# A change to a kernel

A Trainium2 kernel in raw Bass. Each change is traced through the code before it is run; then its result is given, and at the end why.

## The inputs

From the reference program:

~~~python
kernel_name = 'mk_early_fusion_d2_tok_img1024_r4_4190af'
~~~

The reference program's inputs, by name, type and shape:

~~~text
x: float32 [16, 3, 96, 96]
txt: float32 [16, 77, 256]
L0_tok_W: float32 [768, 256]
L0_tok_b: float32 [256]
L0_tok_cls_token: float32 [1, 1, 256]
L0_attn_Wqkv: float32 [256, 768]
L0_attn_bqkv: float32 [768]
L0_attn_Wproj: float32 [256, 256]
L0_attn_bproj: float32 [256]
L0_ffn_W1: float32 [8, 256, 1024]
L0_ffn_b1: float32 [8, 1024]
L0_ffn_W2: float32 [8, 1024, 256]
L0_ffn_b2: float32 [8, 256]
L0_ffn_Wr: float32 [256, 8]
L0_ffn_br: float32 [8]
L1_attn_qkv_w: float32 [256, 256]
L1_attn_temp: float32 [16, 1]
L1_attn_out_w: float32 [256, 256]
L1_attn_out_b: float32 [256]
L1_ffn_weight: float32 [256, 256]
L1_ffn_bias: float32 [256]
L1_ffn_so_conv_w: float32 [64, 4]
L1_ffn_so_conv_b: float32 [64]
L1_ffn_so_gamma: float32 [64]
L1_ffn_so_beta: float32 [64]
L1_ffn_so_lin_w: float32 [256, 64]
L1_ffn_so_lin_b: float32 [256]
L1_ffn_si_conv_w: float32 [64, 4]
L1_ffn_si_conv_b: float32 [64]
L1_ffn_si_gamma: float32 [64]
L1_ffn_si_beta: float32 [64]
L1_ffn_si_lin_w: float32 [256, 64]
L1_ffn_si_lin_b: float32 [256]
~~~

## The kernel

This version passes the check below. Parts that the changes do not touch are left out, as marked.

~~~python
from contextlib import ExitStack
import concourse.bass as bass
from concourse import mybir
F32 = mybir.dt.float32
BF16 = mybir.dt.bfloat16
ALU = mybir.AluOpType
ACT = mybir.ActivationFunctionType
AX = mybir.AxisListType
B = 16
T = 114
NP = 36
C = 256
KT = C // 128
PK = 768 // 128
GB = 4
G = B // GB
GT = GB * T
NH, HD = 16, 16
HQ = 4
NQ = NH // HQ
E = 8
HID = 1024
HT = HID // 128
EPS = 1e-5
TOPK = 32
NEG = -1.0e30
def early_fusion(nc: bass.Bass, patches, h_base, tok_w, wkv, wq, bkv, bq, wproj, bproj, mask4, ident,
                 w1, b1, w2, b2, wr, br, tssa_w, temp, head_of, head_to, out_w, out_b,
                 conv_col, conv_mask, conv_b, gamma, beta, lin_w, lin_b, ffn_w, ffn_bias, out):
    with ExitStack() as ctx:
        def sb(name, shape, dt=F32):
            return ctx.enter_context(nc.sbuf_tensor(name, shape, dt))
        def sem(name):
            return ctx.enter_context(nc.semaphore(name))
        bank = [ctx.enter_context(nc.psum_tensor(f"bank{i}", [128, 512], F32)) for i in range(8)]
        H = sb("h", [T, B, C])
        ID = sb("identity", [128, 128])
        EP = sb("eps", [128, 1])
        ONE = sb("ones_row", [1, 128])
        XN = sb("x_normed", [T, GB, C])
        XT = sb("x_normed_T", [128, KT, GT])
        ST = sb("ln_stats", [T, B, 6])
        MV = sb("ln_mean_var", [T, B, 2])
        SD = sb("ln_std", [T, B])
        RS = sb("ln_rstd", [T, B])
        h_loaded = sem("h_loaded")
# ... lines 47 to 62 left out
        with ExitStack() as p1:
            PT = p1.enter_context(nc.sbuf_tensor("patches_T", [128, GB // 2, PK, 128], F32))
            TW = p1.enter_context(nc.sbuf_tensor("tok_w", [128, PK, C], F32))
# ... lines 66 to 116 left out
        with ExitStack() as p2:
            def psb(name, shape, dt=F32):
                return p2.enter_context(nc.sbuf_tensor(name, shape, dt))
            WKV = psb("wkv", [128, KT, NH * 32])
            WQ = psb("wq", [128, KT, NH * 32])
            BKV = psb("bkv", [128, NH])
            BQ = psb("bq", [128, NH])
            WP = psb("wproj", [128, KT, C])
            BP = psb("bproj", [T, C])
            MF = psb("mask4_f", [T, GT])
            MK = psb("mask4", [T, GT], BF16)
            IB = psb("identity_bf", [128, 128], BF16)
            KV = psb("kv_T", [128, T * NH])
            Q = psb("q_T", [128, T * NH])
            VS = psb("v_rows", [T, NH, GB, 32])
            PR = psb("probs", [T, 2, GB, GT])
            PTR = psb("probs_T", [T, 2, GB, GT])
            MX = psb("row_max", [T, GB, HQ])
            YT = psb("y_T", [128, 2, GT])
            RD = psb("row_sum_recip", [T, HQ, GB])
            YN = psb("y_normed", [T, GB, C])
            YNT = psb("y_normed_T", [128, KT, GT])
# ... lines 139 to 145 left out
            y_in_psum, yT_ready, yrow_in_psum, y_normed, rd_made = (sem(n) for n in ("y_psum", "yT", "yrow_psum", "y_normed", "rd_made"))
# ... lines 147 to 344 left out
        with ExitStack() as p3:
            def psb(name, shape, dt=F32):
                return p3.enter_context(nc.sbuf_tensor(name, shape, dt))
            X2T = psb("moe_x_T", [128, KT, B * T])
            WG = psb("expert_weight", [T, E, B])
            W1 = psb("w1", [128, 2, KT, HID])
            W2 = psb("w2", [128, 2, HT, C])
            B1 = psb("b1", [128, 2, HT])
            WR = psb("wr", [128, KT, E])
            BR = psb("br", [E, 1])
            B2 = psb("b2", [E, C])
            LT = psb("logits_T", [E, GT])
            LG = psb("logits", [T, GB, E])
            M8 = psb("logits_sorted", [T, GB, E])
            KEEP = psb("kept", [T, GB, E])
            EX = psb("gate_exp", [T, GB, E])
            SM = psb("gate_sum", [T, GB])
            GT8 = psb("gates", [T, GB, E])
            GTT = psb("gates_T", [E, GT])
            HB = psb("hidden", [128, 4, GT])
            ld, wld = sem("router_loaded"), [sem(f"experts_loaded{i}") for i in range(2)]
            xn_ready, xnT_in_psum, xnT_ready = sem("m_xn"), sem("m_xnT_psum"), sem("m_xnT")
            lT_in_psum, lT_ready, l_in_psum = sem("lT_psum"), sem("lT"), sem("l_psum")
            gate, gate_exp, gT_in_psum, gT_ready = sem("gate"), sem("gate_exp_made"), sem("gT_psum"), sem("gT")
            bias_in_psum, bias_added = sem("b2_psum"), sem("b2_added")
            hid_in_psum, hid_ready, y_in_psum, y_added = (sem(n) for n in ("hid_psum", "hid", "moe_y_psum", "moe_added"))
            st_made = sem("m_stats_made")
            on_vector, on_scalar = finish_norm("ln2")
# ... lines 373 to 378 left out
            with nc.Block() as block:
                @block.sync
                def _(sp):
                    for dst, src in ((WR, wr), (BR, br), (B2, b2)):
                        sp.dma_start(dst[:], src).then_inc(ld, 16)
                    load_expert(sp, 0, 0)
                    load_expert(sp, 1, 1)
                @block.scalar
                def _(act):
                    on_scalar(act)
                    act.wait_ge(ld, 48)
                    with act.Fori(0, G) as g:
                        for k in range(KT):
                            act.wait_ge(xnT_in_psum, g * KT + k + 1)
                            act.activation(X2T[:, k, bass.ds(g * GT, GT)], bank[4 + k][:, 0:GT], ACT.Copy).then_inc(xnT_ready, 1)
                        act.wait_ge(lT_in_psum, g + 1)
                        act.activation(LT[:], bank[0][0:E, 0:GT], ACT.Identity, bias=BR[:]).then_inc(lT_ready, 1)
                        act.wait_ge(gate, g * 7 + 3)
                        act.activation(EX[:], EX[:], ACT.Exp).then_inc(gate_exp, 1)
                        act.wait_ge(gT_in_psum, g + 1)
                        act.activation(GTT[:], bank[2][0:E, 0:GT], ACT.Copy).then_inc(gT_ready, 1)
                @block.vector
                def _(dve):
                    on_vector(dve)
                    dve.sem_inc(bias_added, GB)
                    with dve.Fori(0, G) as g:
                        normalise(dve, g, xn_ready)
                        dve.wait_ge(l_in_psum, g + 1)
                        dve.tensor_copy(LG[:], bank[1][0:T, 0:GB * E].rearrange("p (b e) -> p b e", e=E)).then_inc(gate, 1)
                        after(dve, gate, g * 7 + 1)
                        for b in range(GB):
                            ins = dve.max(M8[:, b, :], LG[:, b, :])
                        ins.then_inc(gate, 1)
                        dve.wait_ge(gate, g * 7 + 2)
                        dve.tensor_tensor(KEEP[:], LG[:], M8[:, :, 1:2].to_broadcast([T, GB, E]), ALU.is_ge)
                        dve.tensor_tensor(EX[:], LG[:], M8[:, :, 0:1].to_broadcast([T, GB, E]), ALU.subtract).then_inc(gate, 1)
                        dve.wait_ge(gate_exp, g + 1)
                        dve.tensor_tensor(EX[:], EX[:], KEEP[:], ALU.mult).then_inc(gate, 1)
                        dve.wait_ge(gate, g * 7 + 4)
                        dve.tensor_reduce(SM[:], EX[:], AX.X, ALU.add).then_inc(gate, 1)
                        dve.wait_ge(gate, g * 7 + 5)
                        dve.reciprocal(SM[:], SM[:]).then_inc(gate, 1)
                        dve.wait_ge(gate, g * 7 + 6)
                        dve.tensor_tensor(WG[:, :, bass.ds(g * GB, GB)].rearrange("p e b -> p b e"), EX[:],
                                          SM[:].rearrange("p (b a) -> p b a", a=1).to_broadcast([T, GB, E]), ALU.mult)
                        dve.tensor_tensor(GT8[:], EX[:],
                                          SM[:].rearrange("p (b a) -> p b a", a=1).to_broadcast([T, GB, E]), ALU.mult).then_inc(gate, 1)
                        for j in range(GB):
                            b = g * GB + j
                            dve.wait_ge(bias_in_psum, g * GB + j + 1)
                            dve.tensor_tensor(row(H, b), bank[3 + 4 * (j % 2)][0:T, 0:C], row(H, b), ALU.add).then_inc(bias_added, 1)
                    dve.wait_ge(gate, 7 * G)
                    dve.wait_ge(bias_added, B + GB)
                @block.tensor
                def _(pe):
                    pe.wait_ge(ld, 48)
                    with pe.Fori(0, G) as g:
                        pe.wait_ge(xn_ready, g * GB + GB)
                        for k in range(KT):
                            for b in range(GB):
                                mm = pe.transpose(bank[4 + k][:, b * T:b * T + T], XN[:, b, k * 128:k * 128 + 128], ID[0:T, 0:T])
                            mm.then_inc(xnT_in_psum, 1)
                        pe.wait_ge(xnT_ready, g * KT + KT)
                        for k in range(KT):
                            mm = pe.matmul(bank[0][0:E, 0:GT], WR[:, k, :], X2T[:, k, bass.ds(g * GT, GT)], start=k == 0, stop=k == KT - 1)
                        mm.then_inc(lT_in_psum, 1)
                        after(pe, lT_ready, g + 1)
                        for b in range(GB):
                            mm = pe.transpose(bank[1][0:T, b * E:b * E + E], LT[:, b * T:b * T + T], ID[0:E, 0:E])
                        mm.then_inc(l_in_psum, 1)
                        pe.wait_ge(gate, g * 7 + 7)
                        for b in range(GB):
                            mm = pe.transpose(bank[2][0:E, b * T:b * T + T], GT8[:, b, :], ID[0:T, 0:T])
                        mm.then_inc(gT_in_psum, 1)
                        pe.wait_ge(gT_ready, g + 1)
                        for b in range(GB):
                            pe.wait_ge(bias_added, g * GB + b + GB - 1)
                            pe.matmul(bank[3 + 4 * (b % 2)][0:T, 0:C], GTT[:, b * T:b * T + T], B2[:, :], start=True, stop=True).then_inc(bias_in_psum, 1)
            with nc.Block() as block:
                @block.sync
                def _(sp):
                    with sp.Fori(1, E // 2) as p:
                        for s in range(2):
                            sp.wait_ge(y_in_psum, p * (2 * G * GB) + (s - 1) * G * GB)
                            load_expert(sp, p * 2 + s, s)
                @block.scalar
                def _(act):
                    act.sem_inc(hid_ready, 2)
                    with act.Fori(0, E // 2) as p:
                        for s in range(2):
                            with act.Fori(0, G) as g:
                                act.wait_ge(wld[s], p * 48 + 48)
                                u = p * (2 * G) + g + s * G
                                for i in range(HT):
                                    act.wait_ge(hid_in_psum, u * HT + i + 1)
                                    act.activation(HB[:, i % 4, :], bank[4 + i % 2][:, 0:GT], ACT.Gelu, bias=B1[:, s, i:i + 1]).then_inc(hid_ready, 1)
                @block.vector
                def _(dve):
                    dve.sem_inc(y_added, GB)
                    with dve.Fori(0, E // 2) as p:
                        for s in range(2):
                            with dve.Fori(0, G) as g:
                                u = p * (2 * G) + g + s * G
                                for j in range(GB):
                                    b = g * GB + j
                                    dve.wait_ge(y_in_psum, u * GB + j + 1)
                                    wge = WG[:, bass.ds(p * 2 + s, 1), bass.ds(b, 1)].rearrange("p a c -> p (a c)")
                                    dve.scalar_tensor_tensor(out=row(H, b), in0=bank[j][0:T, 0:C], scalar=wge,
                                                             in1=row(H, b), op0=ALU.mult, op1=ALU.add).then_inc(y_added, 1)
                    dve.wait_ge(y_added, E * B + GB)
                    for b in range(B):
                        dve.bn_stats(ST[:, b, :], H[:, b, :]).then_inc(st_made, 1)
                    dve.wait_ge(st_made, B)
                @block.tensor
                def _(pe):
                    with pe.Fori(0, E // 2) as p:
                        for s in range(2):
                            with pe.Fori(0, G) as g:
                                pe.wait_ge(wld[s], p * 48 + 48)
                                u = p * (2 * G) + g + s * G
                                def hidden(i):
                                    pe.wait_ge(hid_ready, u * HT + i + 1)
                                    for k in range(KT):
                                        mm = pe.matmul(bank[4 + i % 2][:, 0:GT], W1[:, s, k, i * 128:i * 128 + 128],
                                                       X2T[:, k, bass.ds(g * GT, GT)], start=k == 0, stop=k == KT - 1)
                                    mm.then_inc(hid_in_psum, 1)
                                hidden(0)
                                for i in range(HT):
                                    if i + 1 < HT:
                                        hidden(i + 1)
                                    pe.wait_ge(hid_ready, u * HT + i + 3)
                                    if i == 0:
                                        pe.wait_ge(y_added, u * GB + GB)
                                    for b in range(GB):
                                        mm = pe.matmul(bank[b][0:T, 0:C], HB[:, i % 4, b * T:b * T + T], W2[:, s, i, :],
                                                       start=i == 0, stop=i == HT - 1)
                                        if i == HT - 1:
                                            mm.then_inc(y_in_psum, 1)
        with ExitStack() as p4:
            def psb(name, shape, dt=F32):
                return p4.enter_context(nc.sbuf_tensor(name, shape, dt))
            AW = psb("tssa_w", [128, KT, C])
            OW = psb("out_w", [128, KT, C])
            OB = psb("out_b", [T, C])
            TM = psb("temp", [T, NH])
            HO = psb("head_of", [128, KT, NH])
            HTO = psb("head_to", [NH, KT, 128])
            WT = psb("w_T", [128, KT, GT])
            WSQ = psb("w_sq_T", [128, KT, GT])
            NS = psb("norm_sq", [128, KT, GB])
            RI = psb("head_of_scaled", [128, KT, GB, NH])
            SC = psb("tssa_score", [T, GB, NH])
            SX = psb("tssa_max", [T, GB])
            PI = psb("pi", [T, GB, NH])
            PIT = psb("pi_T", [NH, GT])
            AA = psb("pi_w_sq", [128, KT, GT])
            DOT = psb("dots", [128, KT, GB])
            SP_ = psb("pi_sum", [128, KT, GB])
            OT = psb("tssa_out_T", [128, KT, GT])
# ... lines 538 to 543 left out
            NC_ = 18
# ... lines 545 to 665 left out
        with ExitStack() as p5:
            def psb(name, shape, dt=F32):
                return p5.enter_context(nc.sbuf_tensor(name, shape, dt))
            CC = psb("conv_col", [128, KT, 2])
            CM = psb("conv_mask", [128, KT, 64])
            CWT = psb("conv_w", [128, KT, 128])
            CB = psb("conv_b", [128, 1])
            GA = psb("gamma", [128, 1])
            BE = psb("beta", [128, 1])
            LW = psb("lin_w", [128, C])
            LB = psb("lin_b", [1, 2 * C])
            FW = psb("ffn_w", [128, KT, C])
            FB = psb("ffn_bias", [T, C])
            XC = psb("gate_pre", [128, B * T])
            XA = psb("gate_act", [128, B * T])
            FU = psb("full", [T, B, C])
            X4 = psb("x_kept", [T, B, C])
            CST = psb("bn_stats", [128, G, 6])
            CMV = psb("bn_mean_var", [128, 2])
            CS = psb("bn_scale_bias", [128, 4])
# ... lines 686 to 764 left out
            NB = 2
            XAB = psb("gate_act_step", [128, NB, T])
            M8 = psb("top8", [T, NB, 2, 8])
            NM = psb("neg_max", [T, NB, 2])
            EE = psb("score_exp", [T, NB, 2, C])
            E8 = psb("top8_exp", [T, NB, 2, 8])
            REM = psb("score_rest", [T, NB, 2, C])
            SS = psb("score_sum", [T, NB, 2])
            XS = psb("x_sparse", [T, NB, C])
            OS = psb("out_sparse", [T, NB, C])
            XST = psb("x_sparse_T", [128, NB, KT, T])
            OO = psb("out_tile", [T, NB, C])
            xab, l_in_psum, m8, ee, top, xs_ready, xsT_in_psum, xsT, in_psum, oo, stored = (
                sem(n) for n in ("xab", "ffn_l_psum", "m8", "ee", "topk", "xs", "xsT_psum", "xsT", "in_psum", "oo", "stored"))
            NT = 10 * NB
# ... lines 780 to 879 left out
def _layout(i):
# ... lines 881 to 900 left out
    o["bkv"] = np.tile(np.concatenate([bb[1], bb[2]], -1).T, (GB, 1))
    o["bq"] = np.tile(np.concatenate([bb[0], np.zeros_like(bb[0])], -1).T, (GB, 1))
    o["wproj"] = kt(a["L0_attn_Wproj"])
    rep = lambda v: np.tile(v.reshape(1, -1), (T, 1))
    o["bproj"] = rep(a["L0_attn_bproj"])
    m = np.where(np.arange(T)[None, :] <= np.arange(T)[:, None], 0.0, NEG)
    o["mask4"] = np.tile(m, (1, HQ)).astype(f)
# ... lines 908 to 914 left out
    o["tssa_w"] = kt(a["L1_attn_qkv_w"].T)
# ... lines 916 to 931 left out
def kernel(**inputs):
# ... lines 933 to 937 left out
    args = {k: nc.dram_tensor(f"in_{k}", v.shape, _mybir.dt.from_np(v.dtype), kind="ExternalInput").ap() for k, v in arrays.items()}
    args["out"] = nc.dram_tensor("out", (B, T, C), F32, kind="ExternalOutput").ap()
# ... lines 940 to 943 left out
~~~

## The check

Each version is built for the chip and then run in the instruction-level simulator with its race detector on. The run must end, and the outputs must be finite and agree with the reference within bounds. A version can fail by a data race, a semaphore race, a deadlock, NaN or inf, wrong values, a read of memory that it has not written, or a refusal by the build. The simulator fills memory that was never written with NaN and refuses most reads of bytes that still belong to an earlier tile.

## Change 1, to the kernel above

~~~diff
--- before.py
+++ after.py
@@ -24,8 +24,15 @@
 EPS = 1e-5
 TOPK = 32
 NEG = -1.0e30
+I32 = mybir.dt.int32
+NBLK = -(-B * T // 128)
+ROW = C + E
+RAT = [0]
+for _w in (128, NBLK + 1, 1, 1, 1, E * B, E * B, T):
+    RAT.append(RAT[-1] + _w)
+RCOLS = RAT[-1]
 def early_fusion(nc: bass.Bass, patches, h_base, tok_w, wkv, wq, bkv, bq, wproj, bproj, mask4, ident,
-                 w1, b1, w2, b2, wr, br, tssa_w, temp, head_of, head_to, out_w, out_b,
+                 w1, b1, w2, b2, wr, br, route_consts, tssa_w, temp, head_of, head_to, out_w, out_b,
                  conv_col, conv_mask, conv_b, gamma, beta, lin_w, lin_b, ffn_w, ffn_bias, out):
     with ExitStack() as ctx:
         def sb(name, shape, dt=F32):
@@ -33,6 +40,8 @@
         def sem(name):
             return ctx.enter_context(nc.semaphore(name))
         bank = [ctx.enter_context(nc.psum_tensor(f"bank{i}", [128, 512], F32)) for i in range(8)]
+        x_rows = nc.dram_tensor("x_rows", (B * T + 128, ROW), F32, kind="Internal").ap()
+        h_rows = nc.dram_tensor("h_rows", (B * T + 128, C), F32, kind="Internal").ap()
         H = sb("h", [T, B, C])
         ID = sb("identity", [128, 128])
         EP = sb("eps", [128, 1])
@@ -345,175 +354,331 @@
         with ExitStack() as p3:
             def psb(name, shape, dt=F32):
                 return p3.enter_context(nc.sbuf_tensor(name, shape, dt))
-            X2T = psb("moe_x_T", [128, KT, B * T])
-            WG = psb("expert_weight", [T, E, B])
+            XG = psb("moe_rows", [T, B, ROW])
+            KEEPB = psb("kept_bf", [T, E, B], BF16)
             W1 = psb("w1", [128, 2, KT, HID])
             W2 = psb("w2", [128, 2, HT, C])
             B1 = psb("b1", [128, 2, HT])
-            WR = psb("wr", [128, KT, E])
-            BR = psb("br", [E, 1])
-            B2 = psb("b2", [E, C])
-            LT = psb("logits_T", [E, GT])
-            LG = psb("logits", [T, GB, E])
-            M8 = psb("logits_sorted", [T, GB, E])
-            KEEP = psb("kept", [T, GB, E])
-            EX = psb("gate_exp", [T, GB, E])
-            SM = psb("gate_sum", [T, GB])
-            GT8 = psb("gates", [T, GB, E])
-            GTT = psb("gates_T", [E, GT])
-            HB = psb("hidden", [128, 4, GT])
-            ld, wld = sem("router_loaded"), [sem(f"experts_loaded{i}") for i in range(2)]
-            xn_ready, xnT_in_psum, xnT_ready = sem("m_xn"), sem("m_xnT_psum"), sem("m_xnT")
-            lT_in_psum, lT_ready, l_in_psum = sem("lT_psum"), sem("lT"), sem("l_psum")
-            gate, gate_exp, gT_in_psum, gT_ready = sem("gate"), sem("gate_exp_made"), sem("gT_psum"), sem("gT")
-            bias_in_psum, bias_added = sem("b2_psum"), sem("b2_added")
-            hid_in_psum, hid_ready, y_in_psum, y_added = (sem(n) for n in ("hid_psum", "hid", "moe_y_psum", "moe_added"))
-            st_made = sem("m_stats_made")
-            on_vector, on_scalar = finish_norm("ln2")
+            RC = psb("route_consts", [128, RCOLS])
+            IDX = psb("token_of_slot", [128, E, NBLK], I32)
+            TB = psb("expert_counts", [1, 3 * E], I32)
+            iota1, thr, pidx, pad, negpad, bidx, reset, tri = (RC[:, a:b] for a, b in zip(RAT[:-1], RAT[1:]))
+            wld = [sem(f"experts_loaded{i}") for i in range(2)]
             def load_expert(sp, e, s):
                 for dst, src in ((W1[:, s], w1), (W2[:, s], w2), (B1[:, s], b1)):
                     src = src[e] if isinstance(e, int) else src[bass.ds(e, 1)]
                     if not isinstance(e, int):
                         src = src.rearrange("a p k n -> (a p) k n") if len(src.shape) == 4 else src.rearrange("a p k -> (a p) k")
                     sp.dma_start(dst, src).then_inc(wld[s], 16)
-            with nc.Block() as block:
-                @block.sync
-                def _(sp):
-                    for dst, src in ((WR, wr), (BR, br), (B2, b2)):
-                        sp.dma_start(dst[:], src).then_inc(ld, 16)
-                    load_expert(sp, 0, 0)
-                    load_expert(sp, 1, 1)
-                @block.scalar
-                def _(act):
-                    on_scalar(act)
-                    act.wait_ge(ld, 48)
-                    with act.Fori(0, G) as g:
-                        for k in range(KT):
-                            act.wait_ge(xnT_in_psum, g * KT + k + 1)
-                            act.activation(X2T[:, k, bass.ds(g * GT, GT)], bank[4 + k][:, 0:GT], ACT.Copy).then_inc(xnT_ready, 1)
-                        act.wait_ge(lT_in_psum, g + 1)
-                        act.activation(LT[:], bank[0][0:E, 0:GT], ACT.Identity, bias=BR[:]).then_inc(lT_ready, 1)
-                        act.wait_ge(gate, g * 7 + 3)
-                        act.activation(EX[:], EX[:], ACT.Exp).then_inc(gate_exp, 1)
-                        act.wait_ge(gT_in_psum, g + 1)
-                        act.activation(GTT[:], bank[2][0:E, 0:GT], ACT.Copy).then_inc(gT_ready, 1)
-                @block.vector
-                def _(dve):
-                    on_vector(dve)
-                    dve.sem_inc(bias_added, GB)
-                    with dve.Fori(0, G) as g:
-                        normalise(dve, g, xn_ready)
-                        dve.wait_ge(l_in_psum, g + 1)
-                        dve.tensor_copy(LG[:], bank[1][0:T, 0:GB * E].rearrange("p (b e) -> p b e", e=E)).then_inc(gate, 1)
-                        after(dve, gate, g * 7 + 1)
-                        for b in range(GB):
-                            ins = dve.max(M8[:, b, :], LG[:, b, :])
-                        ins.then_inc(gate, 1)
-                        dve.wait_ge(gate, g * 7 + 2)
-                        dve.tensor_tensor(KEEP[:], LG[:], M8[:, :, 1:2].to_broadcast([T, GB, E]), ALU.is_ge)
-                        dve.tensor_tensor(EX[:], LG[:], M8[:, :, 0:1].to_broadcast([T, GB, E]), ALU.subtract).then_inc(gate, 1)
-                        dve.wait_ge(gate_exp, g + 1)
-                        dve.tensor_tensor(EX[:], EX[:], KEEP[:], ALU.mult).then_inc(gate, 1)
-                        dve.wait_ge(gate, g * 7 + 4)
-                        dve.tensor_reduce(SM[:], EX[:], AX.X, ALU.add).then_inc(gate, 1)
-                        dve.wait_ge(gate, g * 7 + 5)
-                        dve.reciprocal(SM[:], SM[:]).then_inc(gate, 1)
-                        dve.wait_ge(gate, g * 7 + 6)
-                        dve.tensor_tensor(WG[:, :, bass.ds(g * GB, GB)].rearrange("p e b -> p b e"), EX[:],
-                                          SM[:].rearrange("p (b a) -> p b a", a=1).to_broadcast([T, GB, E]), ALU.mult)
-                        dve.tensor_tensor(GT8[:], EX[:],
-                                          SM[:].rearrange("p (b a) -> p b a", a=1).to_broadcast([T, GB, E]), ALU.mult).then_inc(gate, 1)
-                        for j in range(GB):
-                            b = g * GB + j
-                            dve.wait_ge(bias_in_psum, g * GB + j + 1)
-                            dve.tensor_tensor(row(H, b), bank[3 + 4 * (j % 2)][0:T, 0:C], row(H, b), ALU.add).then_inc(bias_added, 1)
-                    dve.wait_ge(gate, 7 * G)
-                    dve.wait_ge(bias_added, B + GB)
-                @block.tensor
-                def _(pe):
-                    pe.wait_ge(ld, 48)
-                    with pe.Fori(0, G) as g:
-                        pe.wait_ge(xn_ready, g * GB + GB)
-                        for k in range(KT):
+            with ExitStack() as p3a:
+                def psb(name, shape, dt=F32):
+                    return p3a.enter_context(nc.sbuf_tensor(name, shape, dt))
+                WR = psb("wr", [128, KT, E])
+                BR = psb("br", [E, 1])
+                B2 = psb("b2", [E, C])
+                LT = psb("logits_T", [E, GT])
+                LG = psb("logits", [T, GB, E])
+                M8 = psb("logits_sorted", [T, GB, E])
+                KEEP = psb("kept", [T, GB, E])
+                EX = psb("gate_exp", [T, GB, E])
+                SM = psb("gate_sum", [T, GB])
+                GT8 = psb("gates", [T, GB, E])
+                GTT = psb("gates_T", [E, GT])
+                ZR = psb("zero_rows", [128, ROW])
+                ld = sem("router_loaded")
+                xn_ready, xnT_in_psum, xnT_ready = sem("m_xn"), sem("m_xnT_psum"), sem("m_xnT")
+                lT_in_psum, lT_ready, l_in_psum = sem("lT_psum"), sem("lT"), sem("l_psum")
+                gate, gate_exp, gT_in_psum, gT_ready = sem("gate"), sem("gate_exp_made"), sem("gT_psum"), sem("gT")
+                bias_in_psum, bias_added = sem("b2_psum"), sem("b2_added")
+                x_copied, zeros_set, rows_stored = sem("x_copied"), sem("zeros_set"), sem("rows_stored")
+                on_vector, on_scalar = finish_norm("ln2")
+                with nc.Block() as block:
+                    @block.sync
+                    def _(sp):
+                        for dst, src in ((WR, wr), (BR, br), (B2, b2), (RC, route_consts)):
+                            sp.dma_start(dst[:], src).then_inc(ld, 16)
+                        load_expert(sp, 0, 0)
+                        load_expert(sp, 1, 1)
+                        sp.wait_ge(zeros_set, 1)
+                        sp.dma_start(x_rows[B * T:, :], ZR[:]).then_inc(rows_stored, 16)
+                        sp.dma_start(h_rows[B * T:, :], ZR[:, 0:C]).then_inc(rows_stored, 16)
+                        with sp.Fori(0, G) as g:
+                            four = bass.ds(g * GB, GB)
+                            sp.wait_ge(x_copied, g + 1)
+                            sp.wait_ge(gate, g * 7 + 7)
+                            sp.dma_start(x_rows[0:B * T, :].rearrange("(b t) c -> t b c", t=T)[:, four, :], XG[:, four, :]).then_inc(rows_stored, 16)
+                            sp.wait_ge(bias_added, g * GB + 2 * GB)
+                            sp.dma_start(h_rows[0:B * T, :].rearrange("(b t) c -> t b c", t=T)[:, four, :], H[:, four, :]).then_inc(rows_stored, 16)
+                        sp.wait_ge(rows_stored, 16 * (2 + 2 * G))
+                    @block.gpsimd
+                    def _(pool):
+                        pool.memset(ZR[:], 0.0).then_inc(zeros_set, 1)
+                        with pool.Fori(0, G) as g:
+                            after(pool, xn_ready, g * GB + GB)
+                            pool.tensor_copy(XG[:, bass.ds(g * GB, GB), 0:C], XN[:]).then_inc(x_copied, 1)
+                    @block.scalar
+                    def _(act):
+                        on_scalar(act)
+                        act.wait_ge(ld, 64)
+                        with act.Fori(0, G) as g:
+                            for k in range(KT):
+                                act.wait_ge(xnT_in_psum, g * KT + k + 1)
+                                act.activation(XT[:, k, :], bank[4 + k][:, 0:GT], ACT.Copy).then_inc(xnT_ready, 1)
+                            act.wait_ge(lT_in_psum, g + 1)
+                            act.activation(LT[:], bank[0][0:E, 0:GT], ACT.Identity, bias=BR[:]).then_inc(lT_ready, 1)
+                            act.wait_ge(gate, g * 7 + 3)
+                            act.activation(EX[:], EX[:], ACT.Exp).then_inc(gate_exp, 1)
+                            act.wait_ge(gT_in_psum, g + 1)
+                            act.activation(GTT[:], bank[2][0:E, 0:GT], ACT.Copy).then_inc(gT_ready, 1)
+                    @block.vector
+                    def _(dve):
+                        on_vector(dve)
+                        dve.sem_inc(bias_added, GB)
+                        with dve.Fori(0, G) as g:
+                            four = bass.ds(g * GB, GB)
+                            normalise(dve, g, xn_ready)
+                            dve.wait_ge(l_in_psum, g + 1)
+                            dve.tensor_copy(LG[:], bank[1][0:T, 0:GB * E].rearrange("p (b e) -> p b e", e=E)).then_inc(gate, 1)
+                            after(dve, gate, g * 7 + 1)
                             for b in range(GB):
-                                mm = pe.transpose(bank[4 + k][:, b * T:b * T + T], XN[:, b, k * 128:k * 128 + 128], ID[0:T, 0:T])
-                            mm.then_inc(xnT_in_psum, 1)
-                        pe.wait_ge(xnT_ready, g * KT + KT)
-                        for k in range(KT):
-                            mm = pe.matmul(bank[0][0:E, 0:GT], WR[:, k, :], X2T[:, k, bass.ds(g * GT, GT)], start=k == 0, stop=k == KT - 1)
-                        mm.then_inc(lT_in_psum, 1)
-                        after(pe, lT_ready, g + 1)
-                        for b in range(GB):
-                            mm = pe.transpose(bank[1][0:T, b * E:b * E + E], LT[:, b * T:b * T + T], ID[0:E, 0:E])
-                        mm.then_inc(l_in_psum, 1)
-                        pe.wait_ge(gate, g * 7 + 7)
-                        for b in range(GB):
-                            mm = pe.transpose(bank[2][0:E, b * T:b * T + T], GT8[:, b, :], ID[0:T, 0:T])
-                        mm.then_inc(gT_in_psum, 1)
-                        pe.wait_ge(gT_ready, g + 1)
-                        for b in range(GB):
-                            pe.wait_ge(bias_added, g * GB + b + GB - 1)
-                            pe.matmul(bank[3 + 4 * (b % 2)][0:T, 0:C], GTT[:, b * T:b * T + T], B2[:, :], start=True, stop=True).then_inc(bias_in_psum, 1)
-            with nc.Block() as block:
-                @block.sync
-                def _(sp):
-                    with sp.Fori(1, E // 2) as p:
+                                ins = dve.max(M8[:, b, :], LG[:, b, :])
+                            ins.then_inc(gate, 1)
+                            dve.wait_ge(gate, g * 7 + 2)
+                            second = M8[:, :, 1:2].to_broadcast([T, GB, E])
+                            dve.tensor_tensor(KEEPB[:, :, four].rearrange("p e b -> p b e"), LG[:], second, ALU.is_ge)
+                            dve.tensor_tensor(KEEP[:], LG[:], second, ALU.is_ge)
+                            dve.tensor_tensor(EX[:], LG[:], M8[:, :, 0:1].to_broadcast([T, GB, E]), ALU.subtract).then_inc(gate, 1)
+                            dve.wait_ge(gate_exp, g + 1)
+                            dve.tensor_tensor(EX[:], EX[:], KEEP[:], ALU.mult).then_inc(gate, 1)
+                            dve.wait_ge(gate, g * 7 + 4)
+                            dve.tensor_reduce(SM[:], EX[:], AX.X, ALU.add).then_inc(gate, 1)
+                            dve.wait_ge(gate, g * 7 + 5)
+                            dve.reciprocal(SM[:], SM[:]).then_inc(gate, 1)
+                            dve.wait_ge(gate, g * 7 + 6)
+                            inv = SM[:].rearrange("p (b a) -> p b a", a=1).to_broadcast([T, GB, E])
+                            dve.tensor_tensor(XG[:, four, C:C + E], EX[:], inv, ALU.mult)
+                            dve.tensor_tensor(GT8[:], EX[:], inv, ALU.mult).then_inc(gate, 1)
+                            for j in range(GB):
+                                b = g * GB + j
+                                dve.wait_ge(bias_in_psum, g * GB + j + 1)
+                                dve.tensor_tensor(row(H, b), bank[3 + 4 * (j % 2)][0:T, 0:C], row(H, b), ALU.add).then_inc(bias_added, 1)
+                            dve.wait_ge(x_copied, g + 1)
+                        dve.wait_ge(gate, 7 * G)
+                        dve.wait_ge(bias_added, B + GB)
+                    @block.tensor
+                    def _(pe):
+                        pe.wait_ge(ld, 64)
+                        with pe.Fori(0, G) as g:
+                            pe.wait_ge(xn_ready, g * GB + GB)
+                            for k in range(KT):
+                                for b in range(GB):
+                                    mm = pe.transpose(bank[4 + k][:, b * T:b * T + T], XN[:, b, k * 128:k * 128 + 128], ID[0:T, 0:T])
+                                mm.then_inc(xnT_in_psum, 1)
+                            pe.wait_ge(xnT_ready, g * KT + KT)
+                            for k in range(KT):
+                                mm = pe.matmul(bank[0][0:E, 0:GT], WR[:, k, :], XT[:, k, :], start=k == 0, stop=k == KT - 1)
+                            mm.then_inc(lT_in_psum, 1)
+                            after(pe, lT_ready, g + 1)
+                            for b in range(GB):
+                                mm = pe.transpose(bank[1][0:T, b * E:b * E + E], LT[:, b * T:b * T + T], ID[0:E, 0:E])
+                            mm.then_inc(l_in_psum, 1)
+                            pe.wait_ge(gate, g * 7 + 7)
+                            for b in range(GB):
+                                mm = pe.transpose(bank[2][0:E, b * T:b * T + T], GT8[:, b, :], ID[0:T, 0:T])
+                            mm.then_inc(gT_in_psum, 1)
+                            pe.wait_ge(gT_ready, g + 1)
+                            for b in range(GB):
+                                pe.wait_ge(bias_added, g * GB + b + GB - 1)
+                                pe.matmul(bank[3 + 4 * (b % 2)][0:T, 0:C], GTT[:, b * T:b * T + T], B2[:, :], start=True, stop=True).then_inc(bias_in_psum, 1)
+            with ExitStack() as p3b:
+                def psb(name, shape, dt=F32):
+                    return p3b.enter_context(nc.sbuf_tensor(name, shape, dt))
+                TRI = psb("before", [T, T], BF16)
+                ONES = psb("ones_bf", [T, 128], BF16)
+                CN = psb("count", [T, E * B])
+                INC = psb("count_incl", [T, E * B])
+                P1 = psb("place", [T, E * B])
+                GE = psb("place_ge", [T, E * B, NBLK + 1], BF16)
+                HI = psb("place_block", [T, E * B])
+                LO = psb("place_lane", [T, E * B])
+                OH = psb("block_onehot", [T, E * B, 3, NBLK], BF16)
+                OL = psb("lane_onehot", [T, 2, B, 128], BF16)
+                LS = psb("slot_sums", [128, E, 3, NBLK])
+                IDF = psb("slot_token", [128, E, NBLK])
+                PF = psb("slot_pad", [128, E, NBLK])
+                NGE = psb("block_used", [1, E, NBLK])
+                TF = psb("counts_f", [1, 3 * E])
+                chain, count_in_psum, lane_made, list_in_psum = sem("list_chain"), sem("count_psum"), sem("lane_made"), sem("list_psum")
+                with nc.Block() as block:
+                    @block.tensor
+                    def _(pe):
+                        pe.wait_ge(chain, 2)
+                        keep = KEEPB[:].rearrange("p e b -> p (e b)")
+                        pe.matmul(bank[0][0:T, 0:E * B], TRI[:], keep, start=True, stop=True)
+                        pe.matmul(bank[1][:, 0:E * B], ONES[:], keep, start=True, stop=True).then_inc(count_in_psum, 1)
+                        for e in range(E):
+                            pe.wait_ge(lane_made, e + 1)
+                            for b in range(B):
+                                mm = pe.matmul(bank[2][:, e * 3 * NBLK:(e + 1) * 3 * NBLK], OL[:, e % 2, b, :],
+                                               OH[:, e * B + b].rearrange("p k j -> p (k j)"), start=b == 0, stop=b == B - 1)
+                            mm.then_inc(list_in_psum, 1)
+                    @block.vector
+                    def _(dve):
+                        n = [0]
+                        def link(ins):
+                            n[0] += 1
+                            ins.then_inc(chain, 1)
+                            dve.wait_ge(chain, n[0])
+                        def last(t, k):
+                            return t.rearrange("p (n a) -> p n a", a=1).to_broadcast([t.shape[0], t.shape[1], k])
+                        def mid(t, k):
+                            return t.rearrange("p (a n) -> p a n", a=1).to_broadcast([t.shape[0], k, t.shape[1]])
+                        link(dve.tensor_copy(TRI[:], tri[0:T]))
+                        link(dve.memset(ONES[:], 1.0))
+                        dve.wait_ge(count_in_psum, 1)
+                        link(dve.tensor_copy(CN[:], bank[1][0:T, 0:E * B]))
+                        link(dve.tensor_tensor_scan(INC[:], reset[0:T], CN[:], 0.0, ALU.mult, ALU.add))
+                        link(dve.tensor_tensor(P1[:], bank[0][0:T, 0:E * B], CN[:], ALU.subtract))
+                        link(dve.tensor_tensor(P1[:], P1[:], INC[:], ALU.add))
+                        link(dve.scalar_tensor_tensor(out=P1[:], in0=P1[:], scalar=1.0, in1=KEEPB[:].rearrange("p e b -> p (e b)"), op0=ALU.add, op1=ALU.mult))
+                        link(dve.tensor_tensor(GE[:], last(P1[:], NBLK + 1), mid(thr[0:T], E * B), ALU.is_ge))
+                        link(dve.tensor_reduce(HI[:], GE[:, :, 1:NBLK + 1], AX.X, ALU.add))
+                        link(dve.scalar_tensor_tensor(out=LO[:], in0=HI[:], scalar=-128.0, in1=P1[:], op0=ALU.mult, op1=ALU.add))
+                        link(dve.tensor_tensor(OH[:, :, 0, :], GE[:, :, 0:NBLK], GE[:, :, 1:NBLK + 1], ALU.subtract))
+                        link(dve.tensor_scalar(OH[:, :, 1, :], OH[:, :, 0, :], pidx[0:T], None, ALU.mult))
+                        link(dve.tensor_tensor(OH[:, :, 2, :], OH[:, :, 0, :], last(bidx[0:T], NBLK), ALU.mult))
+                        for e in range(E):
+                            if e >= 2:
+                                dve.wait_ge(list_in_psum, e - 1)
+                            dve.tensor_tensor(OL[:, e % 2], mid(iota1[0:T], B), last(LO[:, e * B:e * B + B], 128), ALU.is_equal).then_inc(lane_made, 1)
+                        tokens, ahead, upto = TF[:, 0:E], TF[:, E:2 * E], TF[:, 2 * E:]
+                        link(dve.tensor_copy(tokens, INC[0:1, B - 1::B]))
+                        link(dve.tensor_tensor(NGE[:], last(tokens, NBLK), mid(thr[0:1, 0:NBLK], E), ALU.is_ge))
+                        link(dve.tensor_reduce(ahead, NGE[:], AX.X, ALU.add))
+                        link(dve.tensor_tensor_scan(upto, reset[0:1, 1:1 + E], ahead, 0.0, ALU.mult, ALU.add))
+                        link(dve.tensor_tensor(ahead, upto, ahead, ALU.subtract))
+                        link(dve.tensor_copy(TB[:], TF[:]))
+                        dve.wait_ge(list_in_psum, E)
+                        link(dve.tensor_copy(LS[:].rearrange("p e k j -> p (e k j)"), bank[2][:, 0:E * 3 * NBLK]))
+                        link(dve.scalar_tensor_tensor(out=IDF[:], in0=LS[:, :, 2, :], scalar=float(T), in1=LS[:, :, 1, :], op0=ALU.mult, op1=ALU.add))
+                        link(dve.tensor_scalar(PF[:], LS[:, :, 0, :], negpad, pad, ALU.mult, ALU.add))
+                        link(dve.tensor_tensor(IDX[:], IDF[:], PF[:], ALU.add))
+            with ExitStack() as p3c:
+                def psb(name, shape, dt=F32):
+                    return p3c.enter_context(nc.sbuf_tensor(name, shape, dt))
+                IG = psb("gather_tokens", [128, 1], I32)
+                IS = psb("scatter_tokens", [128, 1], I32)
+                GX = psb("gathered", [128, ROW])
+                GXT = psb("gathered_T", [128, KT, 128])
+                GW = psb("gathered_weight", [128, 1])
+                HB = psb("hidden", [128, HT, 128])
+                YW = psb("weighted", [128, C])
+                (idx_copied, gathered, weight_copied, xT_in_psum, xT_ready, hid_in_psum, hid_ready, y_in_psum, y_scaled, scattered, st_made) = (
+                    sem(f"moe_{n}") for n in ("idx_copied", "gathered", "weight_copied", "xT_psum", "xT", "hid_psum", "hid", "y_psum", "y_scaled", "scattered", "stats_made"))
+                h_back = [sem(f"h_back{g}") for g in range(G)]
+                def blocks(eng, body):
+                    with eng.Fori(0, E // 2) as p:
                         for s in range(2):
-                            sp.wait_ge(y_in_psum, p * (2 * G * GB) + (s - 1) * G * GB)
-                            load_expert(sp, p * 2 + s, s)
-                @block.scalar
-                def _(act):
-                    act.sem_inc(hid_ready, 2)
-                    with act.Fori(0, E // 2) as p:
-                        for s in range(2):
-                            with act.Fori(0, G) as g:
-                                act.wait_ge(wld[s], p * 48 + 48)
-                                u = p * (2 * G) + g + s * G
-                                for i in range(HT):
-                                    act.wait_ge(hid_in_psum, u * HT + i + 1)
-                                    act.activation(HB[:, i % 4, :], bank[4 + i % 2][:, 0:GT], ACT.Gelu, bias=B1[:, s, i:i + 1]).then_inc(hid_ready, 1)
-                @block.vector
-                def _(dve):
-                    dve.sem_inc(y_added, GB)
-                    with dve.Fori(0, E // 2) as p:
-                        for s in range(2):
-                            with dve.Fori(0, G) as g:
-                                u = p * (2 * G) + g + s * G
-                                for j in range(GB):
-                                    b = g * GB + j
-                                    dve.wait_ge(y_in_psum, u * GB + j + 1)
-                                    wge = WG[:, bass.ds(p * 2 + s, 1), bass.ds(b, 1)].rearrange("p a c -> p (a c)")
-                                    dve.scalar_tensor_tensor(out=row(H, b), in0=bank[j][0:T, 0:C], scalar=wge,
-                                                             in1=row(H, b), op0=ALU.mult, op1=ALU.add).then_inc(y_added, 1)
-                    dve.wait_ge(y_added, E * B + GB)
-                    for b in range(B):
-                        dve.bn_stats(ST[:, b, :], H[:, b, :]).then_inc(st_made, 1)
-                    dve.wait_ge(st_made, B)
-                @block.tensor
-                def _(pe):
-                    with pe.Fori(0, E // 2) as p:
-                        for s in range(2):
-                            with pe.Fori(0, G) as g:
-                                pe.wait_ge(wld[s], p * 48 + 48)
-                                u = p * (2 * G) + g + s * G
-                                def hidden(i):
-                                    pe.wait_ge(hid_ready, u * HT + i + 1)
-                                    for k in range(KT):
-                                        mm = pe.matmul(bank[4 + i % 2][:, 0:GT], W1[:, s, k, i * 128:i * 128 + 128],
-                                                       X2T[:, k, bass.ds(g * GT, GT)], start=k == 0, stop=k == KT - 1)
-                                    mm.then_inc(hid_in_psum, 1)
-                                hidden(0)
-                                for i in range(HT):
-                                    if i + 1 < HT:
-                                        hidden(i + 1)
-                                    pe.wait_ge(hid_ready, u * HT + i + 3)
-                                    if i == 0:
-                                        pe.wait_ge(y_added, u * GB + GB)
-                                    for b in range(GB):
-                                        mm = pe.matmul(bank[b][0:T, 0:C], HB[:, i % 4, b * T:b * T + T], W2[:, s, i, :],
-                                                       start=i == 0, stop=i == HT - 1)
-                                        if i == HT - 1:
-                                            mm.then_inc(y_in_psum, 1)
+                            e = p * 2 + s
+                            tokens = eng.value_load(TB[0:1, bass.ds(e, 1)], min_val=0, max_val=B * T)
+                            ahead = eng.value_load(TB[0:1, bass.ds(e + E, 1)], min_val=0, max_val=E * NBLK)
+                            with eng.Fori(0, NBLK) as j:
+                                with eng.If(tokens > j * 128):
+                                    body(ahead + j, e, s, j, p)
+                with nc.Block() as block:
+                    @block.sync
+                    def _(sp):
+                        with sp.Fori(1, E // 2) as p:
+                            for s in range(2):
+                                done = sp.value_load(TB[0:1, bass.ds(p * 2 + s + 2 * E - 2, 1)], min_val=0, max_val=E * NBLK)
+                                sp.wait_ge(y_in_psum, done + 1)
+                                sp.wait_ge(wld[s], p * 48)
+                                load_expert(sp, p * 2 + s, s)
+                        sp.wait_ge(y_scaled, 1)
+                        total = sp.value_load(TB[0:1, 3 * E - 1:3 * E], min_val=1, max_val=E * NBLK)
+                        sp.wait_ge(scattered, total * 16 + 32)
+                        for g in range(G):
+                            sp.dma_start(H[:, g * GB:g * GB + GB, :], h_rows[g * GT:g * GT + GT, :].rearrange("(b t) c -> t b c", t=T)).then_inc(h_back[g], 16)
+                    @block.gpsimd
+                    def _(pool):
+                        def add_block(u):
+                            after(pool, y_scaled, u + 1)
+                            pool.indirect_dma_start(h_rows, bass.IndirectOffsetOnAxis(ap=IS[:], axis=0), YW[:], None, compute_op=ALU.add).then_inc(scattered, 16)
+                        pool.tensor_copy(IS[:], RC[:, RAT[3]:RAT[3] + 1])
+                        pool.tensor_copy(IG[:], RC[:, RAT[3]:RAT[3] + 1]).then_inc(idx_copied, 1)
+                        pool.wait_ge(idx_copied, 1)
+                        add_block(0)
+                        def body(u, e, s, j, p):
+                            pool.wait_ge(scattered, u * 16 + 16)
+                            after(pool, idx_copied, u * 2 + 1)
+                            pool.tensor_copy(IS[:], IG[:]).then_inc(idx_copied, 1)
+                            pool.wait_ge(idx_copied, u * 2 + 2)
+                            pool.wait_ge(xT_in_psum, u + 1)
+                            after(pool, weight_copied, u + 1)
+                            pool.tensor_copy(IG[:], IDX[:].rearrange("p e j -> p (e j)")[:, bass.ds(e * NBLK + j, 1)]).then_inc(idx_copied, 1)
+                            after(pool, idx_copied, u * 2 + 3)
+                            pool.indirect_dma_start(GX[:], None, x_rows, bass.IndirectOffsetOnAxis(ap=IG[:], axis=0)).then_inc(gathered, 16)
+                            add_block(u)
+                        blocks(pool, body)
+                        total = pool.value_load(TB[0:1, 3 * E - 1:3 * E], min_val=1, max_val=E * NBLK)
+                        pool.wait_ge(scattered, total * 16 + 16)
+                        after(pool, idx_copied, total * 2 + 1)
+                        pool.tensor_copy(IS[:], IG[:]).then_inc(idx_copied, 1)
+                        after(pool, idx_copied, total * 2 + 2)
+                        add_block(total)
+                    @block.scalar
+                    def _(act):
+                        act.sem_inc(hid_ready, GB)
+                        def body(u, e, s, j, p):
+                            act.wait_ge(wld[s], p * 48 + 48)
+                            for i in range(HT):
+                                act.wait_ge(hid_in_psum, u * HT + i + 1)
+                                at = 128 * (i // 4)
+                                act.activation(HB[:, i, :], bank[i % 4][:, at:at + 128], ACT.Gelu, bias=B1[:, s, i:i + 1]).then_inc(hid_ready, 1)
+                        blocks(act, body)
+                    @block.vector
+                    def _(dve):
+                        dve.sem_inc(weight_copied, 1)
+                        dve.memset(YW[:], 0.0).then_inc(y_scaled, 1)
+                        def body(u, e, s, j, p):
+                            dve.wait_ge(y_scaled, u + 1)
+                            dve.wait_ge(gathered, u * 16 + 16)
+                            dve.tensor_copy(GW[:], GX[:, bass.ds(e + C, 1)]).then_inc(weight_copied, 1)
+                            dve.wait_ge(xT_in_psum, u + 2)
+                            dve.tensor_copy(GXT[:].rearrange("p k t -> p (k t)"), bank[4][:, 0:KT * 128]).then_inc(xT_ready, 1)
+                            dve.wait_ge(weight_copied, u + 2)
+                            dve.wait_ge(scattered, u * 16 + 32)
+                            dve.wait_ge(y_in_psum, u + 2)
+                            dve.tensor_scalar(YW[:], bank[5][:, 0:C], GW[:], None, ALU.mult).then_inc(y_scaled, 1)
+                        blocks(dve, body)
+                        for g in range(G):
+                            dve.wait_ge(h_back[g], 16)
+                            for b in range(g * GB, g * GB + GB):
+                                dve.bn_stats(ST[:, b, :], H[:, b, :]).then_inc(st_made, 1)
+                        dve.wait_ge(st_made, B)
+                    @block.tensor
+                    def _(pe):
+                        pe.sem_inc(xT_in_psum, 1)
+                        pe.sem_inc(y_in_psum, 1)
+                        def body(u, e, s, j, p):
+                            pe.wait_ge(gathered, u * 16 + 16)
+                            for k in range(KT):
+                                mm = pe.transpose(bank[4][:, k * 128:k * 128 + 128], GX[:, k * 128:k * 128 + 128], ID[:, :])
+                            mm.then_inc(xT_in_psum, 1)
+                            pe.wait_ge(wld[s], p * 48 + 48)
+                            pe.wait_ge(xT_ready, u + 1)
+                            for i in range(HT):
+                                pe.wait_ge(hid_ready, u * HT + i + 1)
+                                at = 128 * (i // 4)
+                                for k in range(KT):
+                                    mm = pe.matmul(bank[i % 4][:, at:at + 128], W1[:, s, k, i * 128:i * 128 + 128], GXT[:, k, :], start=k == 0, stop=k == KT - 1)
+                                mm.then_inc(hid_in_psum, 1)
+                            pe.wait_ge(y_scaled, u + 1)
+                            for i in range(HT):
+                                pe.wait_ge(hid_ready, u * HT + i + 1 + GB)
+                                mm = pe.matmul(bank[5][:, 0:C], HB[:, i, :], W2[:, s, i, :], start=i == 0, stop=i == HT - 1)
+                            mm.then_inc(y_in_psum, 1)
+                        blocks(pe, body)
         with ExitStack() as p4:
             def psb(name, shape, dt=F32):
                 return p4.enter_context(nc.sbuf_tensor(name, shape, dt))
@@ -912,6 +1077,11 @@
     o["b2"] = a["L0_ffn_b2"]
     o["wr"] = kt(a["L0_ffn_Wr"])
     o["br"] = a["L0_ffn_br"].reshape(E, 1)
+    lane = np.arange(128.0)
+    parts = [np.tile(lane + 1, (128, 1)), np.tile(128.0 * np.arange(NBLK + 1) + 1, (128, 1)), lane[:, None],
+             B * T + lane[:, None], -B * T - lane[:, None], np.tile(np.arange(float(B)), (128, E)),
+             np.tile(np.arange(B) > 0, (128, E)), lane[:, None] < np.arange(T)]
+    o["route_consts"] = np.concatenate([v.astype(f) for v in parts], 1)
     o["tssa_w"] = kt(a["L1_attn_qkv_w"].T)
     o["temp"] = rep(a["L1_attn_temp"])
     ho = np.repeat(np.eye(NH, dtype=f), HD, axis=0)
~~~

### Trace

1. The hunks in order.
   - Constants: `I32`, `NBLK`, `ROW`, `RAT`, `RCOLS`; new argument `route_consts`.
   - New DRAM tensors: `x_rows` (1952 x 264) and `h_rows` (1952 x 256).
   - p3: `X2T` and `WG` go; `XG`, `KEEPB`, `RC`, `IDX`, `TB` come.
   - p3a: router as before, but through `XT`. Pool copies `XN` to `XG`; SP stores rows to DRAM. New semaphores are `x_copied`, `zeros_set`, `rows_stored`.
   - p3b: builds token lists on Vector and Tensor, banks 0 to 2, semaphores `chain`, `count_in_psum`, `lane_made`, `list_in_psum`.
   - p3c: per-block gather, expert MLP and scatter-add, banks 0 to 5, the `moe_*` semaphores and `h_back`.
   - Host: `route_consts` is built in the layout function.

2. Constant layout. B*T = 1824, so NBLK = 15 and ROW = 264. RAT = 0, 128, 144, 145, 146, 147, 275, 403, 517. The host parts have widths 128, 16, 1, 1, 1, 128, 128, 114, in the same order as `iota1, thr, pidx, pad, negpad, bidx, reset, tri`. `RC[:, RAT[3]:RAT[3] + 1]` is column 145, the pad column, 1824+lane. The largest index is 1951 and both DRAM tensors have 1952 rows, so no access leaves them.

3. Router block, g=0. Can `XN` be overwritten under the pool copy? Vector ends each trip with `dve.wait_ge(x_copied, g + 1)`, before the next `normalise`. Tensor's transposes of `XN` precede `l_in_psum`, which Vector also waits for. `XT` is now one slot: Scalar's g=1 write waits for transposes that Tensor issues after its g=0 logits matmuls, and the tensor engine page says matmuls complete in program order. Scalar also passed `lT_in_psum` g+1 first.

4. Stores. For g=0 SP waits `x_copied` 1 and `gate` 7. `XG[:, four, C:C + E]` is written just before `GT8`, whose increment is the seventh, on a strict FIFO engine. For H the wait is `bias_added` 8: initial 4 plus 4 rows; g=3 needs 20 = B+GB. DMA count: 2 zero stores + 8 = 10, and `16 * (2 + 2 * G)` = 160. Only the full total is waited for, so shared increments cannot mislead. `ZR` is set before `zeros_set`. `ld` gets four DMAs and both readers wait for 64, so `RC` has landed before p3b reuses the p3a space.

5. Counting in p3b. Tensor waits for `chain` 2, which follows `TRI` and `ONES`. Bank 0 holds, at token t, the kept tokens below t; bank 1 holds totals for each (e,b). The scan multiplies by 0 at b=0, so `INC` restarts for each expert. P1 = exclusive count - CN + INC + 1, times kept. For P1 = 1, HI = 0 and LO = 1, lane 0. For P1 = 128, the test against 129 fails, so HI = 0 and LO = 128, lane 127. For P1 = 129, HI = 1 and LO = 1. A token not kept has P1 = 0 and an all-zero `OH` row.

6. Is bf16 enough? The values carried are 0/1, t at most 113 and b at most 15, all exact; sums go to fp32 PSUM, and the reduce of `GE` writes fp32. Each slot receives one token. IDF = 114*b + t. PF is 0 on a used slot and 1824+lane on an empty one. Bank 2 takes 8*45 = 360 fp32 columns, within 512. Each `start` clears bits of the bank but not data, as the Trainium skill's PSUM page states, and every expert's group closes before the next opens, so earlier columns stay.

7. `OL` has two slots. At e=2 Vector waits for `list_in_psum` 1, the end of e=0; at e=7 for 6, the end of e=5. Tensor waits for `lane_made` e+1. Vector reads bank 2 only after `list_in_psum` 8. Each dependent step on `TF` goes through `link`, called on Vector and waiting for its own increment. `reset[0:1, 1:1 + E]` covers b=1..8, all ones, so `upto` is an unbroken running sum. `TB` thus holds tokens, blocks ahead, blocks up to and including.

8. p3c pool, by hand. Before the loop `IS` and `IG` hold pads, `idx_copied` = 1, and the dummy scatter waits for `y_scaled` 1 (the memset), making `scattered` 16. Body u=0: waits 16 and 1; IS copy gives 2; `xT_in_psum` 1 and `weight_copied` 1 come from the initial increments; IG copy gives 3; gather; a second zero scatter gives 32. Body u=1: waits 32 and 3, moves block 0's indices to `IS`, gathers block 1, waits for `y_scaled` 2 and scatters block 0. After the loop, with total N: waits 16N+16 and 2N+1, and the last scatter gives 16N+32, which SP waits for.

9. Could that lag deadlock? Vector in body 0 waits for `scattered` 32, which pool issues in body 0 needing only `y_scaled` 1. Vector then raises `y_scaled` to 2, which pool's body 1 needs. In a middle trip u=10 Vector needs 192, issued by pool's body 10 after `y_scaled` 11, from Vector's body 9. No cycle. An empty expert enters no body, and u stays consecutive because `ahead` does not move.

10. `IG` overwritten while a gather reads it? `weight_copied` u+1 implies Vector saw `gathered` for u-1. `GX` has two readers: `xT_in_psum` u+1 covers Tensor and `weight_copied` u+1 covers Vector. `YW` is rewritten only after `scattered` u*16+32. `GW` is rewritten after `y_scaled` u+1, the end of its last reader.

11. Scatter-add hazards. The DMA page warns about duplicate destinations and overlapping accumulates. Inside a block, tokens of one expert are distinct and pads differ by lane. Across blocks `pool.wait_ge(scattered, u * 16 + 16)` serialises them. The initial `h_rows` stores ended in p3a.

12. PSUM in p3c. `hid_ready` begins at 4. Hidden i waits for u*8+i+1, so the activation four back is done: i=4 writes bank 0 at column 128 after Scalar has read hidden 0. At i=0, u=1 the wait is 9, meaning five activations, index 4, the last reader of bank 0. The y matmul i waits for u*8+i+5, activation i done. Bank 5 is guarded by `y_scaled` u+1, bank 4 by `xT_ready` from the previous body. The next body's `HB` writes follow hidden matmuls issued after this body's y matmuls.

13. Expert reload, p=1, s=0: `TB` index 2+16-2 = 16, blocks through expert 0; `y_in_psum` done+1 includes the initial 1. That result needed all Scalar reads of `B1` too. p=3, s=1 reads index 21, expert 5. `wld[s]` is first awaited to p*48, so loads of two rounds never mix.

14. Return of H: SP reloads four groups after the final scatter, each on its own `h_back[g]`; Vector waits for 16 before `bn_stats`. Scratch in p3b is about 24 KiB for `GE`, `OH` and `OL`, and `X2T` has gone, so space is not near a limit.

15. `after`, `finish_norm` and `normalise` are not printed. Register use of the nested `Fori`/`If` with loaded values cannot be judged from these lines, and the Trainium skill does not say how many registers the builder grants.

16. Weighing: no ordering or arithmetic fault was found. The riskiest new access is the accumulating scatter into `h_rows`, closed by `pool.wait_ge(scattered, u * 16 + 16)` and the unique pad rows. The remaining risk is a builder refusal or a detector objection in the dynamic control flow. The forecast is a pass.

Verdict before the run: it passes the check (chance of passing: 77 in 100).

### Result

The version passed the check.

## Why change 1 passed

A near version failed with a data race:

~~~text
RaceCondition: Single-core race (core 0)
WRITE(gathered_weight) without proper synchronization with prior op READ(gathered_weight) which is DVE instruction #431, but this WRITE is only synchronized with DVE instructions through #430.
[cut]
~~~

From that version to this one (the hunks that bear on the fault; 6 others are left out):

~~~diff
--- before.py
+++ after.py
@@ -640,4 +642,5 @@
                         dve.memset(YW[:], 0.0).then_inc(y_scaled, 1)
                         def body(u, e, s, j, p):
+                            dve.wait_ge(y_scaled, u + 1)
                             dve.wait_ge(gathered, u * 16 + 16)
                             dve.tensor_copy(GW[:], GX[:, bass.ds(e + C, 1)]).then_inc(weight_copied, 1)
~~~

The easiest place to break is the reuse of the single `GW` column. Vector writes it with `dve.tensor_copy(GW[:], GX[:, bass.ds(e + C, 1)])` and reads it at the end of the body in `dve.tensor_scalar(YW[:], bank[5][:, 0:C], GW[:], None, ALU.mult)`.

`gathered` does not order the next write after that read. Pool issues gather u before `add_block(u)`, and only `add_block(u)` waits for `y_scaled` u+1. Gather u can therefore land while the multiply of block u-1 is still running.

The passing version opens Vector's body with `dve.wait_ge(y_scaled, u + 1)`. The initial memset gives 1 and each body adds 1, so u+1 means that the multiply of block u-1 has completed.

The near version lacks this line. Its message names a WRITE of `gathered_weight` against a READ by DVE #431, synchronized only through #430. The read is likely that multiply, and #430 likely the `GXT` copy before it, which `y_in_psum` covers through `xT_ready`.

The deciding rule, that queue order on Vector does not order this write after the read, comes from the message. The Trainium skill reports stale same-engine reads after writes, not this write after a read; what a chip would do here is not run.

The trace in hindsight. Step 10 decided it: "`GW` is rewritten after `y_scaled` u+1, the end of its last reader", though it did not quote the wait or say that `gathered` alone is too weak.

Step 9 has a false phrase, "needing only `y_scaled` 1". Pool in body 0 also waits for `scattered` 16, `idx_copied` 1, 2 and 3, `xT_in_psum` 1 and `weight_copied` 1. All are met by initial increments or Pool's earlier work, so the conclusion stands.

Steps 8 and 10 rest partly on the left-out `after`. Step 15 left register use open; the pass settles that the build accepts the nested loops and the loaded values, and that the detector accepts the waits made through `after` in this run.

To carry over. When a dynamic loop reuses a one-slot buffer on one engine, check that a wait or an explicit drain ahead of the overwriting instruction covers the completion of the previous trip's last reader; a semaphore for newly arrived input may be raised earlier than that.
